# Graph network: softmax, two GCN, gated edge and two PNA layers

A Trainium2 kernel in raw Bass, and a series of changes to it. Each change is traced through the code, then its result is given.

The kernel runs seven passes over the edges. The edges are cut into two halves of 196 blocks of 512, and each pass takes 49 trips of `U` = 4 blocks. SP loads attributes, masks and seeds, GpSimd gathers node rows, PE transposes and multiplies into PSUM, ACT evaluates functions and issues stores, and DVE runs segmented scans under the masks. Each `Ring` holds four semaphores, one per block position, and keeps for every pass a base that is the sum of what earlier passes add, so `done` can name a block of any pass by one count. In `STAT` the gated edge totals go to `total_d`; in `MSG` SP loads them back as `totals`, `scaled` normalises them two blocks ahead of `step`, and `softplus` and `gate` form the message that is scanned. Between passes, node-level products fill the tables for the next gathers.

## The inputs

The reference program's inputs, by name, type and shape:

~~~text
x: float32 [6250, 64]
src: int32 [200000]
dst: int32 [200000]
edge_attr_128: float32 [200000, 128]
edge_attr_16: float32 [200000, 16]
edge_attr_64: float32 [200000, 64]
L0_gnn_W: float32 [64, 64]
L0_gnn_b: float32 [64]
L1_gnn_W1: float32 [64, 64]
L1_gnn_b1: float32 [64]
L1_gnn_W2: float32 [64, 64]
L1_gnn_b2: float32 [64]
L2_gnn_fc_w: float32 [128, 256]
L2_gnn_fc_b: float32 [128]
L2_gnn_bn1_w: float32 [128]
L2_gnn_bn1_b: float32 [128]
L2_gnn_bn2_w: float32 [64]
L2_gnn_bn2_b: float32 [64]
L3_gnn_We: float32 [2, 16, 64]
L3_gnn_be: float32 [2, 64]
L3_gnn_Wpre: float32 [2, 128, 64]
L3_gnn_bpre: float32 [2, 64]
L3_gnn_Wpost: float32 [2, 448, 64]
L3_gnn_bpost: float32 [2, 64]
L3_gnn_Wlin: float32 [2, 64, 64]
L3_gnn_blin: float32 [2, 64]
L3_gnn_gamma: float32 [2, 64]
L3_gnn_beta: float32 [2, 64]
~~~

## The kernel

This version passes the check below. Parts that the changes do not touch are left out, as marked.

~~~python
import concourse.bass as bass
from concourse import mybir
from contextlib import ExitStack
N, E, F = 6250, 200000, 64
P = 128
NT = -(-N // P)
NP = NT * P
LAST = N - (NT - 1) * P
J = 4
BLK = P * J
U = 4
NB = -(-(-(-(E // 2) // BLK)) // U) * U
H = NB * BLK
IT = NB // U
BASE1 = E - H
OVER = H - BASE1
BIG = 3e38
SOFT, GCN1, GCN2, STAT, MSG, PNA1, PNA2 = range(7)
GATHER = (SOFT, GCN1, GCN2, STAT, PNA1, PNA2)
SCANS = (SOFT, GCN1, GCN2, MSG, PNA1, PNA2)
PNA = (PNA1, PNA2)
UNITS = {SOFT: 3, GCN1: 1, GCN2: 1, MSG: 1, PNA1: 3, PNA2: 3}
GS = 4
GROUPS = [(a, min(a + GS, NT)) for a in range(0, NT, GS)]
NG = len(GROUPS)
class Ring:
    def __init__(self, sem, name, adds):
        self.sems = [sem(f"{name}{u}") for u in range(U)]
        self.adds, self.base, total = adds, {}, 0
        for p in range(7):
            self.base[p] = total
            total += adds.get(p, 0) * IT
    def done(self, engine, p, i, u, back=0):
        own = u >= back
        value = i * self.adds[p] + (self.base[p] + self.adds[p] * own)
        if not (isinstance(value, int) and value <= 0):
            engine.wait_ge(self.sems[u - back if own else u - back + U], value)
    def all_done(self, engine, p):
        for u in range(U):
            engine.wait_ge(self.sems[u], self.base[p] + IT * self.adds[p])
def gnn_kernel(nc, x, src, dst, ea128, ea16, ea64, W0, b0, W1, b1, W2, b2, fcw, fcb, bn1w, bn1b,
               bn2w, bn2b, We, be, Wpre, bpre, Wpost, bpost, Wlin, blin, gamma, beta, out):
    f32, bf16, i32, u16 = mybir.dt.float32, mybir.dt.bfloat16, mybir.dt.int32, mybir.dt.uint16
    ALU, ACT, AX = mybir.AluOpType, mybir.ActivationFunctionType, mybir.AxisListType
    dram = lambda name, shape, dt=f32: nc.dram_tensor(name, shape, dt, kind="Internal").ap()
    keep_d = dram("keep_d", (2, H), bf16)
    table_d = [dram(f"table_d{p}", (NP, F)) for p in range(4)]
    tsrc_d, tdst_d = dram("tsrc_d", (NP, 2 * F)), dram("tdst_d", (NP, 2 * F))
    runs1_d, runs3_d = dram("runs1_d", (2 * H, F)), dram("runs3_d", (2 * H, 3 * F))
    seed_d = dram("seed_d", (2 * H, 2 * F))
    total_d = dram("total_d", (NB, P, 2, BLK))
    ctx = ExitStack()
    with ctx:
        sb = lambda name, shape, dt=f32: ctx.enter_context(nc.sbuf_tensor(name, shape, dt))
        pb = lambda name, shape, dt=f32: ctx.enter_context(nc.psum_tensor(name, shape, dt))
        sem = lambda name: ctx.enter_context(nc.semaphore(name))
        ident, onesN = sb("ident", [P, P]), sb("onesN", [P, P])
        tri, ones = sb("tri", [P, P]), sb("ones", [P, P])
        valid = sb("valid", [P, 1])
        src_all = sb("src_all", [P, 2, NB, J], u16)
        dlo, dhi = sb("dlo", [P, 2, NB, J], bf16), sb("dhi", [P, 2, NB, J], bf16)
        iota = sb("iota", [P, P], bf16)
        idx_src = sb("idx_src", [P, U, 2 * J], i32)
        mid_i, mid_row = sb("mid_i", [2, 1], i32), sb("mid_row", [2, 2 * F])
        feat = sb("feat", [P, NT, 4 * F])
        feat_f = feat[:, :, :].rearrange("p w c -> p (w c)")
        arena = sb("arena", [P, 2 * U * 2 * BLK])
        gat = arena[:, 0:U * 2 * BLK].rearrange("p (u j h c) -> p u j h c", u=U, j=J, h=2)
        seed = arena[:, U * 2 * BLK:2 * U * 2 * BLK].rearrange("p (u h j c) -> p u h j c", u=U, j=J, h=2)
        zbuf = arena[:, 0:U * 2 * BLK].rearrange("p (u n) -> p u n", u=U)
        ebuf = arena[:, U * 2 * BLK:2 * U * 2 * BLK].rearrange("p (u n) -> p u n", u=U)
        gat1 = arena[:, :].rearrange("p (u m) -> p u m", u=U)[:, :, 0:2 * J * F]
        attr = sb("attr", [P, 2, 2 * J * P])
        keep = sb("keep", [P, 2, 2 * BLK], bf16)
        neg, pos = sb("neg", [P, 2, 2 * BLK], bf16), sb("pos", [P, 2, 2 * BLK], bf16)
        res = sb("res", [P, 2, 3, BLK + 1])
        dif, expd = sb("dif", [P, 2, 2 * BLK]), sb("expd", [P, 2, 2 * BLK])
        eT = dif
        totals = feat_f[:, 0:U * 2 * BLK].rearrange("p (u n) -> p u n", u=U)
        msg = dif[:, :, :].rearrange("p a (b n) -> p (a b) n", n=BLK)
        mex = sb("mex", [P, BLK])
        hot_lo = pos[:, :, :].rearrange("p s (n c) -> p s n c", c=P)
        hot_hi = sb("hot_hi", [P, 2, 2 * J, NT], bf16)
        obuf = sb("obuf", [P, 2, 2 * J * 3 * F])
        obuf_f = obuf[:, :, :].rearrange("p s n -> p (s n)")
        xres, tab = sb("xres", [P, NT, F]), sb("tab", [P, NT, F])
        tmp, tmp2 = (arena[:, n * NT * F:(n + 1) * NT * F].rearrange("p (w c) -> p w c", c=F) for n in range(2))
        row0 = sb("row0", [P, 3 * F])
        cnt, pre, endf, flag, full, dinv, amp, mu, var = (
            sb(n, [P, NT]) for n in ("cnt", "pre", "endf", "flag", "full", "dinv", "amp", "mu", "var"))
        endi, starti = sb("endi", [P, NT], i32), sb("starti", [P, NT], i32)
        deglo, deghi = sb("deglo", [P, NT]), sb("deghi", [P, NT])
        aT = expd
        stats = feat[:, :, :].rearrange("p w c -> p (w c)")[:, 0:2 * NB * 6].rearrange("p (n k) -> p n k", k=6)
        agg2 = sb("agg2", [P, 2])
        bnsc, bnbi = sb("bnsc", [P, 2]), sb("bnbi", [P, 2])
        nrow = sb("nrow", [P, 4, F])
        col1 = sb("col1", [P, 4])
        w0T = sb("w0T", [F, F])
        w1s, w2s = sb("w1s", [F, F]), sb("w2s", [F, F])
        wdT, wsT, weT = sb("wdT", [F, P]), sb("wsT", [F, P]), sb("weT", [P, P])
        wtop, wbot = sb("wtop", [F, 2, F]), sb("wbot", [F, 2, F])
        weS, weST = sb("weS", [16, 2, F]), sb("weST", [F, 2, 16])
        cS = sb("cS", [16, 2, F])
        wblk = sb("wblk", [P, 2, J, P])
        wpost = obuf_f[:, 0:512].rearrange("p (l n c) -> p l n c", l=2, n=4)
        wpostT = obuf_f[0:F, 512:1536].rearrange("p (l n c) -> p l n c", l=2, n=4)
        wlin = sb("wlin", [F, 2, F])
        wcomb = sb("wcomb", [P, 2, 2, 2 * F])
        vecs = sb("vecs", [F, 2, 2])
        vecb = obuf_f[0:F, 1536:2048].rearrange("p (l n c) -> p l n c", l=2, n=2)
        fcraw, wraw0 = obuf_f[:, 2048:2304], obuf_f[0:F, 2304:2304 + F]
        B = {n: sb("B" + n, [P, k * F]) for n, k in (
            ("b0", 1), ("b1", 1), ("b2", 1), ("fcb", 2), ("bn2w", 1), ("bn2b", 1), ("bpre", 2),
            ("blin", 2), ("gamma", 2), ("beta", 2))}
        bnw_c, bnb_c = sb("bnw_c", [P, 2]), sb("bnb_c", [P, 2])
        pm = pb("pm", [P, 2, BLK])
        pt = pb("pt", [P, 3, BLK])
        pe_ = pb("pe_", [P, 2, BLK])
        ph = pb("ph", [P, BLK])
        one = lambda ps, k=1: {p: k for p in ps}
        ring = lambda name, adds: Ring(sem, name, adds)
        s_idx = ring("s_idx", one(GATHER))
        s_gat = ring("s_gat", one(GATHER, 2 * J * 16))
        s_att = ring("s_att", {SOFT: 32, STAT: 32, MSG: 32, PNA1: 32, PNA2: 32})
        s_kee = ring("s_kee", one((*SCANS, STAT), 32))
        s_neg = ring("s_neg", one((SOFT, *PNA)))
        s_eT = ring("s_eT", one((STAT, *PNA)))
        s_eC = ring("s_eC", one((STAT, *PNA)))
        s_col = ring("s_col", one(GATHER))
        s_zero_out = ring("s_zero_out", one((GCN1, GCN2), 16))
        s_sed = ring("s_sed", one((STAT,), 32))
        s_seT = ring("s_seT", one((STAT,)))
        s_cus = ring("s_cus", one(GATHER))
        s_hot = ring("s_hot", one((SOFT,)))
        s_hus = ring("s_hus", one((SOFT,)))
        s_dif = ring("s_dif", one((SOFT,)))
        s_exp = ring("s_exp", one((SOFT,)))
        s_abs = ring("s_abs", one((MSG,)))
        s_e1 = ring("s_e1", one((MSG,)))
        s_ln = ring("s_ln", one((MSG,)))
        s_sp = ring("s_sp", one((MSG,)))
        s_sg = ring("s_sg", one((MSG,)))
        s_res = ring("s_res", one((*SCANS, STAT)))
        s_row = ring("s_row", one(SCANS))
        s_rev = ring("s_rev", one(SCANS))
        s_out = ring("s_out", one((*SCANS, STAT), 16))
        s_lk = ring("s_lk", {SOFT: 3, MSG: 3, **one((GCN1, GCN2, STAT, *PNA), 0)})
        s_c, s_ld, s_w, s_wp, s_wc, s_wd = (sem(n) for n in ("s_c", "s_ld", "s_w", "s_wp", "s_wc", "s_wd"))
        s_kw, s_kd, s_dve, s_pre, s_zero = (sem(n) for n in ("s_kw", "s_kd", "s_dve", "s_pre", "s_zero"))
        s_h, s_cum, s_cnt, s_end, s_endg, s_r0, s_free = (sem(n) for n in (
# ... lines 152 to 160 left out
        def feats(w, c):
            return feat[:, w, c * P:(c + 1) * P]
        ENDS = (SOFT, GCN1, GCN2, MSG, PNA1, PNA2)
        CALLS = [
# ... lines 165 to 170 left out
            (feats, P, 2, lambda c: wcomb[:, 0, c, :], 2 * F),
            (lambda w, c: feat[:, w, 0:F], F, 1, lambda c: wtop[:, 1, :], F),
            (feats, P, 2, lambda c: wcomb[:, 1, c, :], 2 * F),
        ]
        STEPS = [(k, g, c) for k, call in enumerate(CALLS) for g in range(NG) for c in range(call[2])]
        first_step = {k: next(n for n, s in enumerate(STEPS) if s[0] == k) for k in range(len(CALLS))}
        calls_before = {SOFT: 0, GCN1: 2, GCN2: 3, STAT: 5, MSG: 5, PNA1: 6, PNA2: 8}
        LOADED = 16 * (4 + 2 * 10 + 6 + 4 + 8 + 2)
        TABLE = {GCN1: 16, GCN2: 32, STAT: 64, PNA1: 80, PNA2: 96}
        SKIP = OVER % BLK
        assert OVER // BLK == 1
        wide = feat[:, :, :].rearrange("p w c -> p (w c)").bitcast(i32)
        EW = 2 * H // P
        cur_i, prev_i, src_i, dst_i, lo_i, hi_i = (wide[:, n * EW:(n + 1) * EW] for n in range(6))
# ... lines 185 to 189 left out
        def _(sp):
            nload = 0
            def load(o, i):
                nonlocal nload
                sp.dma_start(o, i).then_inc(s_ld, 16)
                nload += 1
            for h, e0 in ((0, 0), (1, BASE1)):
                for to, of in ((dst_i, dst), (src_i, src)):
                    sp.dma_start(as_blocks(to)[:, h, :, :], of[e0:e0 + H].rearrange("(b p j) -> p b j", p=P, j=J))\
                      .then_inc(s_pre, 16)
            half = H // P
# ... lines 201 to 222 left out
            for n, v in (("bpre", bpre), ("blin", blin), ("gamma", gamma), ("beta", beta)):
                load(B[n][:, :], v.rearrange("(a l) c -> a (l c)", a=1).broadcast_to([P, 2 * F]))
            for part in range(2):
                for h in range(2):
                    at = slice(h * F, h * F + F)
                    load(bnw_c[at, part:part + 1], bn1w[part * F:part * F + F].rearrange("(c a) -> c a", a=1))
                    load(bnb_c[at, part:part + 1], bn1b[part * F:part * F + F].rearrange("(c a) -> c a", a=1))
            sp.wait_ge(s_zero, 1)
            load(xres[:, 0:NT - 1, :], x[0:(NT - 1) * P, :].rearrange("(w p) c -> p w c", p=P))
            load(xres[0:LAST, NT - 1, :], x[(NT - 1) * P:N, :])
            assert nload * 16 == LOADED
            sp.wait_ge(s_wc, 1)
            for l in range(2):
                for j in range(J):
                    for h in range(2):
                        r = h * F + j * 16
                        sp.dma_start(wblk[r:r + 16, l, j, h * F:h * F + F], cS[:, l, :]).then_inc(s_wd, 16)
            sp.dma_start(mid_i[:, :], dst[H:H + 1].rearrange("(a n) -> a n", a=1).broadcast_to([2, 1])).then_inc(s_mi, 16)
            sp.wait_ge(s_kw, 1)
            for h in range(2):
                sp.dma_start(keep_d[h, :].rearrange("(p n) -> p n", p=P), keep_w[:, h * half:(h + 1) * half]).then_inc(s_kd, 16)
            sp.wait_ge(s_kd, 32)
            def attr_load(p, i, u):
                b = blk(i, u)
                if p == MSG and u % 2 == 0:
                    s_abs.done(sp, p, i, u, back=U - 1)
                    for h in range(2):
                        for part in range(2):
                            sp.dma_start(totals[h * F:h * F + F, u:u + 2, part * BLK:(part + 1) * BLK],
                                         total_d[bass.ds(b, 2), part * F:part * F + F, h, :]
                                         .rearrange("a c n -> c a n")).then_inc(s_att.sems[u + part], 16)
                if p not in (SOFT, STAT, *PNA):
                    return
                s_col.done(sp, p, i, u, back=2)
                for h, e0 in ((0, 0), (1, BASE1)):
                    rows = bass.ds(b * BLK + e0, BLK)
                    if p == SOFT:
                        to = attr[:, u % 2, 0:2 * J * F].rearrange("p (j h c) -> p j h c", j=J, h=2)[:, :, h, :]
                        of = ea64[rows, :].rearrange("(p j) c -> p j c", j=J)
                    elif p == STAT:
                        to = attr[:, u % 2, h * J * P:(h + 1) * J * P]
                        of = ea128[rows, :].rearrange("(p j) c -> p (j c)", j=J)
                    elif p in PNA:
                        to = attr[:, u % 2, h * F:h * F + F]
                        of = ea16[rows, :].rearrange("(p j) c -> p (j c)", j=J)
                    sp.dma_start(to, of).then_inc(s_att.sems[u], 16)
            def seed_work(p, i, u):
                b = blk(i, u)
                if p in (GCN1, GCN2):
                    r0 = (0, H)[p == GCN2]
                    sp.dma_start(seed_d[bass.ds(b * BLK + r0, BLK), :].rearrange("(p j) c -> p (j c)", j=J),
                                 attr[:, 0, 0:J * 2 * F]).then_inc(s_zero_out.sems[u], 16)
                elif p == STAT:
                    s_seT.done(sp, p, i, u, back=U)
                    for h in range(2):
                        sp.dma_start(seed[:, u, h, :, :].rearrange("p j c -> p (j c)"),
                                     seed_d[bass.ds(b * BLK + h * H, BLK), :].rearrange("(p j) c -> p (j c)", j=J))\
                          .then_inc(s_sed.sems[u], 16)
            def mask_load(p, i, u):
                if u % 2:
                    return
                s_res.done(sp, p, i, u, back=U - 1)
                if p == STAT:
                    for h, to in enumerate((keep, neg)):
                        sp.dma_start(to[:, u // 2, :],
                                     keep_d[h:h + 1, bass.ds(blk(i, u) * BLK, 2 * BLK)].broadcast_to([P, 2 * BLK]))\
                          .then_inc(s_kee.sems[u], 16)
                    return
                for h in range(2):
                    sp.dma_start(keep[h * F:h * F + F, u // 2, :],
                                 keep_d[h:h + 1, bass.ds(blk(i, u) * BLK, 2 * BLK)].broadcast_to([F, 2 * BLK]))\
                      .then_inc(s_kee.sems[u], 16)
            ntab = 0
            for p in range(7):
                if p == GCN1:
                    sp.wait_ge(s_at0, 1)
                if p == STAT:
                    s_zero_out.all_done(sp, GCN2)
                    sp.wait_ge(s_td, 16 * 4)
                    sp.wait_ge(s_mid, 16)
                    sp.wait_ge(s_sc, 16 * NT)
                    sp.dma_start(seed_d[H + OVER:H + OVER + 1, :], mid_row[0:1, :]).then_inc(s_mi, 16)
                    sp.wait_ge(s_mi, 32)
                if p == MSG:
                    s_out.all_done(sp, STAT)
                    sp.wait_ge(s_wc, 3)
                for u in range(U):
                    mask_load(p, 0, u)
                    seed_work(p, 0, u)
                    attr_load(p, 0, u)
                with sp.Fori(1, IT) as i:
                    for u in range(U):
                        if p == MSG:
                            attr_load(p, i, u)
                            mask_load(p, i, u)
                        else:
                            mask_load(p, i, u)
                            seed_work(p, i, u)
                            attr_load(p, i, u)
                if p == STAT:
                    s_out.all_done(sp, STAT)
                    sp.dma_start(eT[:, 0, 0:BLK - SKIP], total_d[OVER // BLK, :, 1, SKIP:BLK]).then_inc(s_t1, 16)
                    continue
                s_out.all_done(sp, p)
                r, k = (runs3_d, 3) if UNITS[p] == 3 else (runs1_d, 1)
                if p > 0:
                    sp.wait_ge(s_free, ENDS.index(p))
                sp.dma_start(row0[:, 0:k * F], r[H - 1:H, :].broadcast_to([P, k * F])).then_inc(s_r0, 16)
                if p == GCN2:
                    sp.wait_ge(s_tb, 3)
                    sp.dma_start(tsrc_d.rearrange("(w p) c -> p w c", p=P), feat[:, :, 0:2 * F]).then_inc(s_td, 16)
                    sp.wait_ge(s_tb, 4)
                    sp.dma_start(tdst_d.rearrange("(w p) c -> p w c", p=P), feat[:, :, 2 * F:4 * F]).then_inc(s_td, 16)
                elif p != PNA2:
                    n = {SOFT: 0, GCN1: 1, MSG: 2, PNA1: 3}[p]
                    sp.wait_ge(s_tb, {0: 1, 1: 2, 2: 5, 3: 6}[n])
                    sp.dma_start(table_d[n].rearrange("(w p) c -> p w c", p=P), tab[:, :, :]).then_inc(s_td, 16)
# ... lines 340 to 344 left out
        def _(g):
# ... lines 346 to 359 left out
            def rows(p, i, u):
                s_idx.done(g, p, i, u)
                s_col.done(g, p, i, u, back=U)
                g.sem_inc(s_go, 1)
                table = {SOFT: x, GCN1: table_d[0], GCN2: table_d[1], STAT: tsrc_d,
                         PNA1: table_d[2], PNA2: table_d[3]}[p]
                for h in range(2):
                    for j in range(J):
                        to = gat[:, u, j, h, :] if p == STAT else gat1[:, u, (j * 2 + h) * F:(j * 2 + h + 1) * F]
                        idx = idx_src[:, u, h * J + j:h * J + j + 1]
                        g.indirect_dma_start(out=to, out_offset=None, in_=table,
                                             in_offset=bass.IndirectOffsetOnAxis(ap=idx, axis=0))\
                         .then_inc(s_gat.sems[u], 16)
            nend = 0
            for p in range(7):
                if p != MSG:
                    if p != SOFT:
                        g.wait_ge(s_td, TABLE[p])
                    if p == STAT:
                        g.wait_ge(s_mi, 16)
                        g.indirect_dma_start(out=mid_row[:, :], out_offset=None, in_=tdst_d,
                                             in_offset=bass.IndirectOffsetOnAxis(ap=mid_i[:, 0:1], axis=0)).then_inc(s_mid, 16)
                        for q in (GCN1, GCN2):
                            s_zero_out.all_done(g, q)
                        for w in range(NT):
                            g.indirect_dma_start(out=seed_d, out_offset=bass.IndirectOffsetOnAxis(ap=starti[:, w:w + 1], axis=0),
                                                 in_=feat[:, w, 2 * F:4 * F], in_offset=None,
                                                 bounds_check=2 * H - 1, oob_is_err=False).then_inc(s_sc, 16)
                    for u in range(U):
# ... lines 389 to 396 left out
                if p > 0:
                    g.wait_ge(s_free, ENDS.index(p))
                r, k = (runs3_d, 3) if UNITS[p] == 3 else (runs1_d, 1)
                for w in range(NT):
                    g.indirect_dma_start(out=feat[:, w, F:F + k * F], out_offset=None, in_=r,
                                         in_offset=bass.IndirectOffsetOnAxis(ap=endi[:, w:w + 1], axis=0))\
                     .then_inc(s_endg, 16)
        @block.tensor
        def _(pe):
# ... lines 406 to 408 left out
            def tp(o, i, k):
                return nc.tensor.transpose(o, i, ident[0:k, 0:k])
            pe.wait_ge(s_wp, 1)
            tp(pm[0:F, 0, 0:F], wraw0[:, :], F)
# ... lines 413 to 428 left out
            last.then_inc(s_w, 1)
            pe.wait_ge(s_wc, 1)
            pe.wait_ge(s_wd, 16 * 16)
            def turn_features(p, i, u):
                if p not in (STAT, *PNA):
                    return
                s_att.done(pe, p, i, u)
                s_eC.done(pe, p, i, u, back=1)
                if p == STAT:
                    for h in range(2):
                        for j in range(J):
                            last = nc.tensor.transpose(pe_[:, h, j:BLK:J], attr[:, u % 2, (h * J + j) * P:(h * J + j + 1) * P], ident[:, :])
                else:
                    last = nc.tensor.transpose(pe_[:, 0, 0:P], attr[:, u % 2, 0:P], ident[:, :])
                last.then_inc(s_eT.sems[u], 1)
            def columns(p, i, u):
# ... lines 445 to 460 left out
                else:
                    for j in range(J):
# ... lines 463 to 467 left out
                        last = mm(to, gat1[:, u, j * P:(j + 1) * P], ident[:, :],
                                  start=(p in (GCN1, GCN2)), stop=True, skip_group_check=True)
                last.then_inc(s_col.sems[u], 1)
            def turn_seeds(p, i, u):
                if p != STAT:
                    return
                s_sed.done(pe, p, i, u)
                s_res.done(pe, p, i, u, back=1)
                for h in range(2):
                    for j in range(J):
                        last = nc.tensor.transpose((pt[:, 0, :], ph[:, :])[h][:, j:BLK:J], seed[:, u, h, j, :], ident[:, :])
                last.then_inc(s_seT.sems[u], 1)
# ... lines 480 to 495 left out
            def small_product(n, o, w, v):
                pe.wait_ge(s_p2s, n)
                mm(o, w, v, start=True, stop=True).then_inc(s_p2d, 1)
            def node_matmuls(calls):
                steps = [n for n, s in enumerate(STEPS) if s[0] in calls]
                def turn(n):
                    k, gr, c = STEPS[n]
                    rows_, width = CALLS[k][0], CALLS[k][1]
                    if n == first_step[k]:
                        pe.wait_ge(s_in, k + 1)
                    if n >= 2:
                        pe.wait_ge(s_tc, n - 1)
                    a, z = GROUPS[gr]
                    for w in range(a, z):
                        last = nc.tensor.transpose(pe_[0:width, n % 2, (w - a) * P:(w - a + 1) * P], rows_(w, c), ident[:, :])
                    last.then_inc(s_tr, 1)
                def product(n):
                    k, gr, c = STEPS[n]
                    _, width, chunks, weight, cols = CALLS[k]
                    G = k * NG + gr
                    pe.wait_ge(s_tc, n + 1)
                    if c == 0 and G >= 2:
                        pe.wait_ge(s_po, G - 1)
                    a, z = GROUPS[gr]
                    for w in range(a, z):
                        last = mm(pm[:, G % 2, (w - a) * cols:(w - a + 1) * cols], aT[0:width, n % 2, (w - a) * P:(w - a + 1) * P],
                                  weight(c), start=(c == 0 and w == a), stop=(c == chunks - 1), skip_group_check=True)
                    last.then_inc(s_mm, 1)
# ... lines 524 to 532 left out
            for p in range(7):
                if p == SOFT:
                    pe.wait_ge(s_wc, 2)
                    mm(ph[:, 0:NT], hot_lo[:, 1, 0, :], hot_hi[:, 1, 0, :], start=True, stop=False, skip_group_check=True).then_inc(s_h, 1)
                if p != SOFT:
# ... lines 538 to 542 left out
                def body(i, end):
                    for u in range(U):
                        nxt, nx2 = (i + (u + 1) // U, (u + 1) % U), (i + (u + 2) // U, (u + 2) % U)
                        if not (end and u + 1 >= U):
                            columns(p, *nxt)
                        if not (end and u + 2 >= U):
                            turn_features(p, *nx2)
                        if not (end and u + 1 >= U):
                            turn_seeds(p, *nxt)
                        turn_back(p, i, u)
# ... lines 553 to 595 left out
        def _(act):
            A = nc.scalar.activation
            def masks(p, i, u):
                if p not in (SOFT, *PNA) or u % 2:
                    return
                v = u // 2
                s_kee.done(act, p, i, u)
                s_res.done(act, p, i, u, back=U - 1)
                if p in PNA:
                    A(pos[:, v, :], keep[:, v, :], ACT.Copy, scale=-BIG, bias=BIG)
                A(neg[:, v, :], keep[:, v, :], ACT.Copy, scale=BIG, bias=-BIG).then_inc(s_neg.sems[u], 1)
            def rows_out(p, i, u):
# ... lines 608 to 617 left out
                act.dma_start(r.rearrange("(h n) c -> h n c", h=2)[:, bass.ds(blk(i, u) * BLK, BLK), :]
                              .rearrange("h (p j) c -> p h (j c)", j=J),
                              to.rearrange("p (h q) -> p h q", h=2)).then_inc(s_out.sems[u], 16)
            def features(p, i, u):
                s_eT.done(act, p, i, u)
                s_col.done(act, p, i, u, back=2)
                s = u % 2
                if p == STAT:
                    A(eT[:, s, :], pe_[:, :, :].rearrange("p h n -> p (h n)"), ACT.Copy).then_inc(s_eC.sems[u], 1)
                else:
                    A(eT[:, s, 0:P], pe_[:, 0, 0:P], ACT.Copy).then_inc(s_eC.sems[u], 1)
            def logs(i, u):
                s_abs.done(act, MSG, i, u)
                A(ebuf[:, u, :], ebuf[:, u, :], ACT.Exp, scale=-1.0).then_inc(s_e1.sems[u], 1)
                s_e1.done(act, MSG, i, u)
                A(ebuf[:, u, :], ebuf[:, u, :], ACT.Ln, bias=1.0).then_inc(s_ln.sems[u], 1)
            def gate(i, u):
                s_sp.done(act, MSG, i, u)
                A(zbuf[:, u, 0:BLK], zbuf[:, u, 0:BLK], ACT.Exp).then_inc(s_sg.sems[u], 1)
            def body(p, i, end):
                for u in range(U):
# ... lines 639 to 662 left out
            def node_copies(calls):
                for n, (k, gr, c) in enumerate(STEPS):
                    if k not in calls:
                        continue
                    act.wait_ge(s_tr, n + 1)
                    if n >= 2:
                        act.wait_ge(s_mm, n - 1)
                    width, cols = CALLS[k][1], (GROUPS[gr][1] - GROUPS[gr][0]) * P
                    A(aT[0:width, n % 2, 0:cols], pe_[0:width, n % 2, 0:cols], ACT.Copy).then_inc(s_tc, 1)
            asked = 0
            def small(o, i, f, **kw):
                nonlocal asked
                asked += 1
                act.wait_ge(s_a2s, asked)
                A(o, i, f, **kw).then_inc(s_a2d, 1)
            act.wait_ge(s_wc, 1)
            for p in range(7):
                if p in (STAT, *PNA):
                    features(p, 0, 0)
                    features(p, 0, 1)
                if p == MSG:
                    small(col1[:, 2:4], col1[:, 0:2], ACT.Sqrt)
                    act.wait_ge(s_wc, 3)
                    act.preload_act_table_set("natural_log_exp_and_others")
                    logs(0, 0)
# ... lines 688 to 709 left out
                elif p == MSG:
# ... lines 711 to 714 left out
                    node_copies([5])
                elif p == PNA1:
                    node_copies([6])
                    small(nrow[:, 2, :], nrow[:, 2, :], ACT.Sqrt)
                    node_copies([7])
                elif p == PNA2:
                    node_copies([8])
                    small(nrow[:, 2, :], nrow[:, 2, :], ACT.Sqrt)
                    small(var[:, :], var[:, :], ACT.Sqrt)
        @block.vector
        def _(dve):
            V = nc.vector
            TT, TS, STT, SCAN = V.tensor_tensor, V.tensor_scalar, V.scalar_tensor_tensor, V.tensor_tensor_scan
            chain = 0
            def link(ins):
                nonlocal chain
                chain += 1
                ins.then_inc(s_dve, 1)
                dve.wait_ge(s_dve, chain)
            asked = [0, 0]
            def ask_scalar():
                asked[0] += 1
                dve.sem_inc(s_a2s, 1)
                dve.wait_ge(s_a2d, asked[0])
            def ask_tensor():
                asked[1] += 1
                dve.sem_inc(s_p2s, 1)
                dve.wait_ge(s_p2d, asked[1])
# ... lines 743 to 756 left out
            def copy_indices(p, i, u, new):
                b = new
                last = TS(idx_src[:, u, :].rearrange("p (h j) -> p h j", h=2), src_all[:, :, bass.ds(b, 1), :].rearrange("p h a j -> p h (a j)"), 0.0, None, ALU.add)
                last.then_inc(s_idx.sems[u], 1)
            link(V.tensor_copy(flat(src_all), src_i))
# ... lines 762 to 779 left out
            for l in range(2):
# ... lines 781 to 784 left out
                link(TT(B["blin"][:, v], pe_[:, l, 4 * F:5 * F], B["blin"][:, v], ALU.add))
                link(TT(B["bpre"][:, v], pe_[:, l, 5 * F:6 * F], B["bpre"][:, v], ALU.add))
                link(V.tensor_copy(cS[:, l, :], pe_[0:16, l, 6 * F:7 * F]))
            dve.sem_inc(s_wc, 1)
            dve.wait_ge(s_kd, 32)
            for s in range(2):
                link(V.memset(hot_lo[:, s, 0, :], 0.0))
                link(V.memset(hot_hi[:, s, 0, :], 0.0))
            dve.sem_inc(s_wc, 1)
            dve.wait_ge(s_h, 1)
            def scan(p, u, k, mask, data, mul=False, low=False):
                s = u % 2
                return SCAN(res[:, s, k, 1:BLK + 1], mask, data, res[:, 1 - s, k, BLK:BLK + 1],
                            ALU.mult if mul else ALU.add, ALU.add if mul else ALU.min if low else ALU.max)
            def chained_on(p, i, u, n, ins):
                ins.then_inc(s_lk.sems[u], 1)
                dve.wait_ge(s_lk.sems[u], i * s_lk.adds[p] + (s_lk.base[p] + n))
            def scaled(i, u):
                s_att.done(dve, MSG, i, u - u % 2)
                s_att.done(dve, MSG, i, u - u % 2 + 1)
                TS(zbuf[:, u, 0:BLK], totals[:, u, 0:BLK], bnsc[:, 0:1], bnbi[:, 0:1], ALU.mult, ALU.add)
                chained_on(MSG, i, u, 1, TS(zbuf[:, u, BLK:], totals[:, u, BLK:2 * BLK], bnsc[:, 1:2], bnbi[:, 1:2],
                                            ALU.mult, ALU.add))
                TS(ebuf[:, u, :].bitcast(i32), zbuf[:, u, :].bitcast(i32), 0x7fffffff, None, ALU.bitwise_and).then_inc(s_abs.sems[u], 1)
            def softplus(i, u):
                s_ln.done(dve, MSG, i, u)
                STT(zbuf[:, u, 0:BLK], zbuf[:, u, 0:BLK], 0.0, ebuf[:, u, 0:BLK], ALU.min, ALU.subtract).then_inc(s_sp.sems[u], 1)
                chained_on(MSG, i, u, 2, STT(msg[:, u, :], zbuf[:, u, BLK:], 0.0, ebuf[:, u, BLK:], ALU.max, ALU.add))
            def step(p, i, u, end):
                s, v, half = u % 2, u // 2, slice((u % 2) * BLK, (u % 2) * BLK + BLK)
                nlink = 0 if p != MSG else 2
                def chained(ins):
                    nonlocal nlink
                    nlink += 1
                    chained_on(p, i, u, nlink, ins)
                if p in GATHER:
                    s_col.done(dve, p, i, u)
                    if not end:
                        copy_indices(p, i, u, i * U + (u + U))
                if p == MSG:
                    if not (end and u + 2 >= U):
                        scaled(i + (u + 2) // U, (u + 2) % U)
                    if not (end and u + 1 >= U):
                        softplus(i + (u + 1) // U, (u + 1) % U)
                if p in SCANS:
                    s_row.done(dve, p, i, u, back=2)
                    s_res.done(dve, p, i, u, back=1)
                if p in (SOFT, *PNA):
                    s_neg.done(dve, p, i, u - u % 2)
                else:
                    s_kee.done(dve, p, i, u - u % 2)
                col = pm[:, s, :]
                if p in (GCN1, GCN2):
# ... lines 838 to 840 left out
                    dve.sem_inc(s_cus.sems[u], 1)
                elif p in PNA:
                    scan(p, u, 0, keep[:, v, half], col, mul=True)
                    scan(p, u, 1, pos[:, v, half], col, low=True)
# ... lines 845 to 847 left out
                elif p == SOFT:
                    V.tensor_copy(res[:, s, 0, 0:1], res[:, 1 - s, 0, BLK:BLK + 1])
                    chained(scan(p, u, 0, neg[:, v, half], col))
                    R = res[:, s, 0, 1:BLK + 1]
                    chained(TT(dif[:, s, 0:BLK], res[:, s, 0, 0:BLK], neg[:, v, half], ALU.add))
                    TT(dif[:, s, BLK:], col, R, ALU.subtract)
                    TT(dif[:, s, 0:BLK], dif[:, s, 0:BLK], R, ALU.subtract).then_inc(s_dif.sems[u], 1)
                    s_hus.done(dve, p, i, u, back=2)
                    for hot, part, n in ((hot_lo, dlo, P), (hot_hi, dhi, NT)):
                        last = TT(hot[:, s, :, :].rearrange("p (h j) c -> p h j c", h=2),
                                  part[:, :, bass.ds(i * U + u, 1), :].rearrange("p h a j -> p h (a j)").unsqueeze(3).broadcast_to([P, 2, J, n]),
                                  iota[:, 0:n].unsqueeze(1).unsqueeze(1).broadcast_to([P, 2, J, n]), ALU.is_equal)
                    last.then_inc(s_hot.sems[u], 1)
# ... lines 861 to 866 left out
                elif p == STAT:
                    s_res.done(dve, p, i, u, back=1)
                    s_seT.done(dve, p, i, u)
                    for h in range(2):
                        last = scan(p, u, h, (keep, neg)[h][:, v, half], (pt[:, 0, :], ph[:, :])[h], mul=True)
                    last.then_inc(s_res.sems[u], 1)
                    s_out.done(dve, p, i, u, back=2)
                    s_res.done(dve, p, i, u)
                    for h in range(2):
# ... lines 876 to 878 left out
                    for h in range(2):
                        V.bn_stats(stats[:, bass.ds(i * U + (u + h * NB), 1), :].rearrange("p a k -> p (a k)"),
                                   expd[:, s, h * BLK:(h + 1) * BLK])
                elif p == MSG:
                    s_sg.done(dve, p, i, u)
                    chained(TT(msg[:, u, :], msg[:, u, :], zbuf[:, u, 0:BLK], ALU.mult))
                    scan(p, u, 0, keep[:, v, half], msg[:, u, :], mul=True).then_inc(s_res.sems[u], 1)
            def edge_pass(p):
                link(V.memset(res[:, 1, :, BLK:BLK + 1], 0.0))
                if p in GATHER and p != SOFT:
                    for u in range(U):
                        copy_indices(p, 0, u, u)
# ... lines 891 to 903 left out
            by_f = lambda a: a.rearrange("p w c -> p c w")
            part = lambda k: feat[:, :, k * F:(k + 1) * F]
            def keep_valid(a):
                link(TS(a[:, NT - 1, :], a[:, NT - 1, :], valid[:, 0:1], None, ALU.mult))
            def layer_norm(a, t, o):
                link(V.reduce_sum(mu[:, :], a, axis=AX.X))
                link(TS(mu[:, :], mu[:, :], 1.0 / F, None, ALU.mult))
                link(TT(a, a, over_f(mu[:, :]), ALU.subtract))
                link(TT(t, a, a, ALU.mult))
                link(V.reduce_sum(var[:, :], t, axis=AX.X))
                link(TS(var[:, :], var[:, :], 1.0 / F, 1e-5, ALU.mult, ALU.add))
                ask_scalar()
                link(V.reciprocal(var[:, :], var[:, :]))
                link(TT(o, a, over_f(var[:, :]), ALU.mult))
# ... lines 918 to 933 left out
            def node_call(k, post):
                dve.sem_inc(s_in, 1)
                cols = CALLS[k][4]
                nstep = [n for n, s in enumerate(STEPS) if s[0] == k]
                for g, (a, z) in enumerate(GROUPS):
                    last = nstep[0] + (g + 1) * CALLS[k][2]
                    dve.wait_ge(s_mm, last)
                    G = k * NG + g
                    post(a, z, pm[:, G % 2, 0:(z - a) * cols].rearrange("p (n c) -> p n c", c=cols)).then_inc(s_po, 1)
                dve.wait_ge(s_po, (k + 1) * NG)
            def ends(p):
                n = ENDS.index(p) + 1
                dve.wait_ge(s_endg, n * NT * 16)
                dve.wait_ge(s_r0, n * 16)
            def whole_sum(k):
                link(TT(tmp[:, :, :], over_w(row0[:, 0:F]), over_f(flag[:, :]), ALU.mult))
                link(TT(part(k), part(k), tmp[:, :, :], ALU.add))
                link(TT(part(k), part(k), over_f(full[:, :]), ALU.mult))
            def table_free(p):
                if p in TABLE:
                    dve.wait_ge(s_td, TABLE[p])
# ... lines 955 to 1009 left out
            def extreme(k, op, sign):
                link(TS(mu[:, :], flag[:, :], 1.0, sign * BIG, ALU.subtract, ALU.mult))
                link(TT(tmp[:, :, :], over_w(row0[:, (k - 1) * F:k * F]), over_f(flag[:, :]), ALU.mult))
                link(TT(tmp[:, :, :], tmp[:, :, :], over_f(mu[:, :]), ALU.add))
            T, T2 = tmp[:, :, :], tmp2[:, :, :]
            X, TAB = xres[:, :, :], tab[:, :, :]
# ... lines 1016 to 1107 left out
                def post(a, z, o):
                    link(TT(tmp[:, a:z, :], o[:, :, F:2 * F], amp[:, a:z].unsqueeze(2).broadcast_to([P, z - a, F]), ALU.mult))
                    return TT(tmp[:, a:z, :], tmp[:, a:z, :], o[:, :, 0:F], ALU.add)
# ... lines 1111 to 1123 left out
_INS = ["x", "src", "dst", "edge_attr_128", "edge_attr_16", "edge_attr_64", "L0_gnn_W", "L0_gnn_b",
# ... lines 1125 to 1128 left out
def kernel(**inputs):
# ... lines 1130 to 1135 left out
    for name in _INS:
        a = _np.ascontiguousarray(inputs[name])
        arrays[f"in_{name}_dram"] = a
        args.append(nc.dram_tensor(f"in_{name}_dram", a.shape, _mybir.dt.from_np(a.dtype), kind="ExternalInput").ap())
    args.append(nc.dram_tensor("out_0_dram", (6250, 64), _mybir.dt.float32, kind="ExternalOutput").ap())
# ... lines 1141 to 1144 left out
~~~

## The check

Each version is built for the chip and then run in the instruction-level simulator with its race detector on. The run must end, and the outputs must be finite and agree with the reference within bounds. A version can fail by a data race (a PSUM bank conflict among them), a semaphore race, a deadlock, NaN or inf, wrong values, a read of memory that it has not written, or a refusal by the build. The simulator fills memory that was never written with NaN and refuses most reads of bytes that still belong to an earlier tile.

## Change 1, to the kernel above

~~~diff
--- before.py
+++ after.py
@@ -122,7 +122,7 @@
         ring = lambda name, adds: Ring(sem, name, adds)
         s_idx = ring("s_idx", one(GATHER))
         s_gat = ring("s_gat", one(GATHER, 2 * J * 16))
-        s_att = ring("s_att", {SOFT: 32, STAT: 32, MSG: 32, PNA1: 32, PNA2: 32})
+        s_att = ring("s_att", {SOFT: 32, STAT: 32, MSG: 64, PNA1: 32, PNA2: 32})
         s_kee = ring("s_kee", one((*SCANS, STAT), 32))
         s_neg = ring("s_neg", one((SOFT, *PNA)))
         s_eT = ring("s_eT", one((STAT, *PNA)))
@@ -250,7 +250,7 @@
                         for part in range(2):
                             sp.dma_start(totals[h * F:h * F + F, u:u + 2, part * BLK:(part + 1) * BLK],
                                          total_d[bass.ds(b, 2), part * F:part * F + F, h, :]
-                                         .rearrange("a c n -> c a n")).then_inc(s_att.sems[u + part], 16)
+                                         .rearrange("a c n -> c a n")).then_inc(s_att.sems[u], 16)
                 if p not in (SOFT, STAT, *PNA):
                     return
                 s_col.done(sp, p, i, u, back=2)
@@ -312,13 +312,9 @@
                     attr_load(p, 0, u)
                 with sp.Fori(1, IT) as i:
                     for u in range(U):
-                        if p == MSG:
-                            attr_load(p, i, u)
-                            mask_load(p, i, u)
-                        else:
-                            mask_load(p, i, u)
-                            seed_work(p, i, u)
-                            attr_load(p, i, u)
+                        mask_load(p, i, u)
+                        seed_work(p, i, u)
+                        attr_load(p, i, u)
                 if p == STAT:
                     s_out.all_done(sp, STAT)
                     sp.dma_start(eT[:, 0, 0:BLK - SKIP], total_d[OVER // BLK, :, 1, SKIP:BLK]).then_inc(s_t1, 16)
@@ -801,7 +797,6 @@
                 dve.wait_ge(s_lk.sems[u], i * s_lk.adds[p] + (s_lk.base[p] + n))
             def scaled(i, u):
                 s_att.done(dve, MSG, i, u - u % 2)
-                s_att.done(dve, MSG, i, u - u % 2 + 1)
                 TS(zbuf[:, u, 0:BLK], totals[:, u, 0:BLK], bnsc[:, 0:1], bnbi[:, 0:1], ALU.mult, ALU.add)
                 chained_on(MSG, i, u, 1, TS(zbuf[:, u, BLK:], totals[:, u, BLK:2 * BLK], bnsc[:, 1:2], bnbi[:, 1:2],
                                             ALU.mult, ALU.add))
~~~

The change has all four `totals` DMAs of a pair increment `s_att.sems[u]`, counts `MSG` as 64 in `s_att`, drops the second wait in `scaled`, and issues `mask_load` before `attr_load` in every pass. Two things are to be checked: whether every semaphore of `s_att` reaches the base that `PNA1` counts from, and whether `mask_load`'s `s_res` wait needs no `totals` load queued behind it.

A pair of `MSG` blocks brings four DMAs of 16, all on `s_att.sems[u]` with `u` 0 or 2. In 49 trips those two semaphores gain 3136; semaphores 1 and 3 stay at the 3136 that `SOFT` and `STAT` left. `Ring` keeps one base for all four, so `PNA1` counts from 6272.

PE's `turn_features` for block 1 of `PNA1` therefore waits for 6304 on semaphore 1, which SP's load has raised to 3168. SP's `attr_load` for block 3 waits through `s_col.done(sp, p, i, u, back=2)` for the `columns` of block 1, which PE issues after that block's transposes. PE and SP hold each other. Both PNA passes together would bring semaphore 1 only to 6272.

The `s_res` wait of `mask_load` needs block 1 of the trip before for `u` 0, and block 3 for `u` 2. Their `scaled` calls reach blocks 3 of that trip and 1 of the current one, both loaded ahead of the wait. The order stalls nothing; the missing counts do.

Verdict: it deadlocks.

Result: the version deadlocked.

~~~text
DeadlockException: Deadlock detected!
simulate(): machine quiescent with 8 timeline(s) still parked — deadlock:
  Core 0: PE waits for SP, SP waits for PE.
  The program has branches, so an instruction said to be still to come may never run.
  Core 0: PE is stuck at I-5658 (EventSemaphore, just before kernel.py:438): s_att1 (Sem109) is 3168 and must be >= 6304. SP I-748 (DMACopy, kernel.py:268) would add 16, but comes 15 instructions after I-702, where SP is stuck; 5 more instructions would add to it.
  Core 0: SP is stuck at I-702 (DMACopy, kernel.py:268): s_col1 (Sem129) is 196 and must be >= 197. PE I-5670 (Matmult, kernel.py:464) would add 1, but comes 10 instructions after I-5658, where PE is stuck; 5 more instructions would add to it.
[cut]
~~~

## Change 2, to the kernel above

~~~diff
--- before.py
+++ after.py
@@ -62,8 +62,6 @@
         iota = sb("iota", [P, P], bf16)
         idx_src = sb("idx_src", [P, U, 2 * J], i32)
         mid_i, mid_row = sb("mid_i", [2, 1], i32), sb("mid_row", [2, 2 * F])
-        feat = sb("feat", [P, NT, 4 * F])
-        feat_f = feat[:, :, :].rearrange("p w c -> p (w c)")
         arena = sb("arena", [P, 2 * U * 2 * BLK])
         gat = arena[:, 0:U * 2 * BLK].rearrange("p (u j h c) -> p u j h c", u=U, j=J, h=2)
         seed = arena[:, U * 2 * BLK:2 * U * 2 * BLK].rearrange("p (u h j c) -> p u h j c", u=U, j=J, h=2)
@@ -76,13 +74,13 @@
         res = sb("res", [P, 2, 3, BLK + 1])
         dif, expd = sb("dif", [P, 2, 2 * BLK]), sb("expd", [P, 2, 2 * BLK])
         eT = dif
-        totals = feat_f[:, 0:U * 2 * BLK].rearrange("p (u n) -> p u n", u=U)
         msg = dif[:, :, :].rearrange("p a (b n) -> p (a b) n", n=BLK)
         mex = sb("mex", [P, BLK])
         hot_lo = pos[:, :, :].rearrange("p s (n c) -> p s n c", c=P)
         hot_hi = sb("hot_hi", [P, 2, 2 * J, NT], bf16)
         obuf = sb("obuf", [P, 2, 2 * J * 3 * F])
         obuf_f = obuf[:, :, :].rearrange("p s n -> p (s n)")
+        feat = sb("feat", [P, NT, 4 * F])
         xres, tab = sb("xres", [P, NT, F]), sb("tab", [P, NT, F])
         tmp, tmp2 = (arena[:, n * NT * F:(n + 1) * NT * F].rearrange("p (w c) -> p w c", c=F) for n in range(2))
         row0 = sb("row0", [P, 3 * F])
@@ -122,7 +120,7 @@
         ring = lambda name, adds: Ring(sem, name, adds)
         s_idx = ring("s_idx", one(GATHER))
         s_gat = ring("s_gat", one(GATHER, 2 * J * 16))
-        s_att = ring("s_att", {SOFT: 32, STAT: 32, MSG: 32, PNA1: 32, PNA2: 32})
+        s_att = ring("s_att", {SOFT: 32, STAT: 32, MSG: 64, PNA1: 32, PNA2: 32})
         s_kee = ring("s_kee", one((*SCANS, STAT), 32))
         s_neg = ring("s_neg", one((SOFT, *PNA)))
         s_eT = ring("s_eT", one((STAT, *PNA)))
@@ -243,17 +241,10 @@
                 sp.dma_start(keep_d[h, :].rearrange("(p n) -> p n", p=P), keep_w[:, h * half:(h + 1) * half]).then_inc(s_kd, 16)
             sp.wait_ge(s_kd, 32)
             def attr_load(p, i, u):
+                if p not in (SOFT, STAT, MSG, *PNA):
+                    return
+                (s_abs if p == MSG else s_col).done(sp, p, i, u, back=2)
                 b = blk(i, u)
-                if p == MSG and u % 2 == 0:
-                    s_abs.done(sp, p, i, u, back=U - 1)
-                    for h in range(2):
-                        for part in range(2):
-                            sp.dma_start(totals[h * F:h * F + F, u:u + 2, part * BLK:(part + 1) * BLK],
-                                         total_d[bass.ds(b, 2), part * F:part * F + F, h, :]
-                                         .rearrange("a c n -> c a n")).then_inc(s_att.sems[u + part], 16)
-                if p not in (SOFT, STAT, *PNA):
-                    return
-                s_col.done(sp, p, i, u, back=2)
                 for h, e0 in ((0, 0), (1, BASE1)):
                     rows = bass.ds(b * BLK + e0, BLK)
                     if p == SOFT:
@@ -265,7 +256,13 @@
                     elif p in PNA:
                         to = attr[:, u % 2, h * F:h * F + F]
                         of = ea16[rows, :].rearrange("(p j) c -> p (j c)", j=J)
-                    sp.dma_start(to, of).then_inc(s_att.sems[u], 16)
+                    if p == MSG:
+                        for part in range(2):
+                            sp.dma_start(attr[h * F:h * F + F, u % 2, part * BLK:(part + 1) * BLK],
+                                         total_d[bass.ds(b, 1), part * F:part * F + F, h, :]
+                                         .rearrange("a c n -> (a c) n")).then_inc(s_att.sems[u], 16)
+                    else:
+                        sp.dma_start(to, of).then_inc(s_att.sems[u], 16)
             def seed_work(p, i, u):
                 b = blk(i, u)
                 if p in (GCN1, GCN2):
@@ -305,20 +302,15 @@
                     sp.wait_ge(s_mi, 32)
                 if p == MSG:
                     s_out.all_done(sp, STAT)
-                    sp.wait_ge(s_wc, 3)
                 for u in range(U):
                     mask_load(p, 0, u)
                     seed_work(p, 0, u)
                     attr_load(p, 0, u)
                 with sp.Fori(1, IT) as i:
                     for u in range(U):
-                        if p == MSG:
-                            attr_load(p, i, u)
-                            mask_load(p, i, u)
-                        else:
-                            mask_load(p, i, u)
-                            seed_work(p, i, u)
-                            attr_load(p, i, u)
+                        mask_load(p, i, u)
+                        seed_work(p, i, u)
+                        attr_load(p, i, u)
                 if p == STAT:
                     s_out.all_done(sp, STAT)
                     sp.dma_start(eT[:, 0, 0:BLK - SKIP], total_d[OVER // BLK, :, 1, SKIP:BLK]).then_inc(s_t1, 16)
@@ -800,10 +792,9 @@
                 ins.then_inc(s_lk.sems[u], 1)
                 dve.wait_ge(s_lk.sems[u], i * s_lk.adds[p] + (s_lk.base[p] + n))
             def scaled(i, u):
-                s_att.done(dve, MSG, i, u - u % 2)
-                s_att.done(dve, MSG, i, u - u % 2 + 1)
-                TS(zbuf[:, u, 0:BLK], totals[:, u, 0:BLK], bnsc[:, 0:1], bnbi[:, 0:1], ALU.mult, ALU.add)
-                chained_on(MSG, i, u, 1, TS(zbuf[:, u, BLK:], totals[:, u, BLK:2 * BLK], bnsc[:, 1:2], bnbi[:, 1:2],
+                s_att.done(dve, MSG, i, u)
+                TS(zbuf[:, u, 0:BLK], attr[:, u % 2, 0:BLK], bnsc[:, 0:1], bnbi[:, 0:1], ALU.mult, ALU.add)
+                chained_on(MSG, i, u, 1, TS(zbuf[:, u, BLK:], attr[:, u % 2, BLK:2 * BLK], bnsc[:, 1:2], bnbi[:, 1:2],
                                             ALU.mult, ALU.add))
                 TS(ebuf[:, u, :].bitcast(i32), zbuf[:, u, :].bitcast(i32), 0x7fffffff, None, ALU.bitwise_and).then_inc(s_abs.sems[u], 1)
             def softplus(i, u):
~~~

The change loads `MSG` totals one block at a time into `attr` instead of in pairs into `totals`, adjusting `s_att` and the waits, and drops SP's `s_wc` wait before `MSG`. Two things are to be checked: whether the `s_abs` wait with `back=2` holds each refill until `scaled` has read that `attr` half, and whether no earlier access to `attr` is pending when `MSG`'s first loads start.

`scaled(i, u)` reads `attr[:, u % 2, ...]` twice, `chained_on` waits for the second read, and only then does the `TS` into `ebuf` add 1 to `s_abs.sems[u]`. With `back=2`, a load for `u` 2 or 3 waits for i + 1 on semaphore 0 or 1, and one for `u` 0 or 1 waits for i on semaphore 2 or 3. Each is the block two earlier, the previous user of that half. Four DMAs of 16 per block make the 64 that `s_att` counts, on all four semaphores. `mask_load` waits for block 1 or 3 of the trip before, whose `step` needs blocks only two ahead, already loaded.

The last readers of `attr` before `MSG` are `STAT`'s transposes. `s_out.all_done(sp, STAT)` covers all 196 blocks; `step` opens each with `s_col.done(dve, p, i, u)`, and `body` issues a block's `columns` after its `turn_features`. Matmuls complete in program order (the Trainium skill, "TensorE: Matmul & The Clock Gate"), so every transpose has read `attr`. The loads also leave `feat`, where `stats` lies, untouched. After `MSG`, SP waits in `s_out.all_done(sp, p)` before `PNA1` loads `attr` again.

Verdict: it passes the check.

Result: the version passed the check.

## Change 3, to the kernel above

~~~diff
--- before.py
+++ after.py
@@ -312,13 +312,9 @@
                     attr_load(p, 0, u)
                 with sp.Fori(1, IT) as i:
                     for u in range(U):
-                        if p == MSG:
-                            attr_load(p, i, u)
-                            mask_load(p, i, u)
-                        else:
-                            mask_load(p, i, u)
-                            seed_work(p, i, u)
-                            attr_load(p, i, u)
+                        mask_load(p, i, u)
+                        seed_work(p, i, u)
+                        attr_load(p, i, u)
                 if p == STAT:
                     s_out.all_done(sp, STAT)
                     sp.dma_start(eT[:, 0, 0:BLK - SKIP], total_d[OVER // BLK, :, 1, SKIP:BLK]).then_inc(s_t1, 16)
@@ -801,7 +797,6 @@
                 dve.wait_ge(s_lk.sems[u], i * s_lk.adds[p] + (s_lk.base[p] + n))
             def scaled(i, u):
                 s_att.done(dve, MSG, i, u - u % 2)
-                s_att.done(dve, MSG, i, u - u % 2 + 1)
                 TS(zbuf[:, u, 0:BLK], totals[:, u, 0:BLK], bnsc[:, 0:1], bnbi[:, 0:1], ALU.mult, ALU.add)
                 chained_on(MSG, i, u, 1, TS(zbuf[:, u, BLK:], totals[:, u, BLK:2 * BLK], bnsc[:, 1:2], bnbi[:, 1:2],
                                             ALU.mult, ALU.add))
~~~

The change issues `mask_load` before `attr_load` in the `MSG` loop as in the other passes, and leaves `scaled` waiting only on the even block's `s_att` semaphore. Two things are to be checked: whether `mask_load`'s `s_res` wait can be met without the `totals` load now behind it, and whether the one remaining wait covers every DMA that fills the part of `totals` that `scaled` reads.

For `u` 0, `mask_load` waits for 196 + i on `s_res.sems[1]`, block 1 of trip i − 1. That `step` calls `scaled` for block 3 of the same trip, loaded in it. For `u` 2 it waits for block 3 of trip i − 1, whose `step` calls `scaled(i, 1)`; `attr_load` for `u` 0 has loaded that pair just before. No load behind the wait is needed.

A pair's four DMAs run `h` outer, `part` inner. Part 0 counts on `s_att.sems[u]`, part 1 on `s_att.sems[u + 1]`. For the first pair, the remaining wait is 3136 + 32 on semaphore 0: both part 0 DMAs. Each spans 64 partitions, hence 16 engines, and an increment lands after all earlier writes of its engine (the Trainium skill, "DMA: Bandwidth & Descriptors"), so the first part 1 DMA is covered too.

The fourth, `h` 1 with `part` 1, is issued after them and nothing covers it. It fills partitions 64 to 127 of the upper `BLK` columns, which the second `TS` reads as `totals[:, u, BLK:2 * BLK]`. That read races the write.

Verdict: it fails with a data race.

Result: the version failed with a data race.

~~~text
RaceCondition: Single-core race (core 0)
READ(feat) without proper synchronization with prior op WRITE(feat) that updates s_att1 to 3168, but this READ only waited on s_att1 >= 3152. The prior op is SDMA packets on HWDGE queue of SP (qSPDynamicHW) engines 0,1,2,3,4,5,6,7,8,9,10,11,12,13,14,15 (#2438 on engine 0).
Prior Instruction I-593 :  SP DMACopy out=[dt.float32@feat_set+803328:[[12544, 64], [1024, 2], [1, 512]]] in=[dt.float32@total_d_set+66048:[[1024, 64], [131072, 2], [1, 512]]] queue=qSPDynamicHW mode=Copy oob_is_err=True cce_op=AluOpType.bypass single_packet=False ant_dge_precooked=False  update:S[s_att1]+=16
[cut]
~~~
